# A change to a kernel

A Trainium2 kernel in raw Bass. Each change is traced through the code before it is run; then its result is given, and at the end why.

## The inputs

From the reference program:

~~~python
kernel_name = 'mk_conv_seq_d2_conv_nhwc512_r4_1bac5c'
~~~

The reference program's inputs, by name, type and shape:

~~~text
x: float32 [4, 16, 16, 128]
L0_conv_ln_g: float32 [128]
L0_conv_ln_b: float32 [128]
L0_conv_wq: float32 [128, 128]
L0_conv_bq: float32 [128]
L0_conv_wv: float32 [128, 128]
L0_conv_bv: float32 [128]
L0_conv_dw_w: float32 [128, 1, 7, 7]
L0_conv_dw_b: float32 [128]
L0_conv_pw_w: float32 [2, 128, 1, 1]
L0_conv_mq_w: float32 [128, 128]
L0_conv_mq_b: float32 [128]
L0_conv_mk_w: float32 [128, 128]
L0_conv_mk_b: float32 [128]
L0_conv_mv_w: float32 [128, 128]
L0_conv_mv_b: float32 [128]
L0_conv_mo_w: float32 [128, 128]
L0_conv_mo_b: float32 [128]
L0_conv_mlp_w: float32 [128, 128]
L0_conv_mlp_b: float32 [128]
L1_conv_gn_gamma: float32 [128]
L1_conv_gn_beta: float32 [128]
L1_conv_wq: float32 [128, 128]
L1_conv_bq: float32 [128]
L1_conv_wk: float32 [128, 128]
L1_conv_bk: float32 [128]
L1_conv_wv: float32 [128, 128]
L1_conv_bv: float32 [128]
L1_conv_wo: float32 [128, 128]
L1_conv_bo: float32 [128]
~~~

## The kernel

This version passes the check below. Parts that the changes do not touch are left out, as marked.

~~~python
from contextlib import ExitStack
import concourse.bass as bass
from concourse import mybir
from concourse.alu_op_type import AluOpType as ALU
F32 = mybir.dt.float32
BF16 = mybir.dt.bfloat16
ACT = mybir.ActivationFunctionType
AX = mybir.AxisListType
P = 128
B, H, W, C = 4, 16, 16, 128
HW = H * W
S = HW // P
T = B * S
NH = 8
HD = C // NH
G = 2
PAIRS = NH // 2
KS, R = 7, 2
OH, OW = H // R, W // R
PIX = OH * OW
VW = 2 * HD
LN_EPS, GN_EPS = 1e-5, 1e-6
GROUP = C // 32
PHASES = R * R
BLK = C // PHASES
N_WARM = 8
def kernel_row(shift, phase):
    k = R * shift + phase + KS // 2
    return k if 0 <= k < KS else None
def reach(shift, n):
    return max(0, -shift), min(n, n - shift)
SHIFT_1D = range(-2, 2)
SHIFTS = sorted(((sy, sx) for sy in SHIFT_1D for sx in SHIFT_1D), key=lambda s: s != (0, 0))
WD_CHUNK = 4
PACKS = {
    "early": [("dw_q", len(SHIFTS) * PHASES), ("ln_g", 1), ("ln_b", 1), ("pw", 2), ("dw_b", 1), ("bq", 1), ("mq_b", 1), ("bv", 1),
              ("mk_b", 1), ("mv_b", 1), ("gn_gamma", 1), ("gn_beta", 1), ("bq1", 1), ("bk1", 1), ("bv1", 1), ("mlp_b", 1),
              ("ident32", BLK), ("ident", P), ("wq_conv", C)],
    "fold": [("wqT", C), ("mq_w", C), ("wvT", C), ("mk_w", C), ("mv_w", C)],
    "mid": [("mo_w", C), ("head_of", 2), ("ones_mask", VW), ("grid_x", G * PIX), ("grid_y", S * G * PIX)],
    "late": [("mlp_w", C), ("wv1T", C), ("wo1", C), ("wq1", C), ("wk1", C), ("group_mean", P), ("group_rest", P)],
}
ROWS = ["bq_conv", "ln_b", "mo_b", "bo1"]
def columns(parts):
    at, out = 0, {}
    for name, n in parts:
        out[name] = (at, at + n)
        at += n
    return out, at
PLACE = {pack: columns(parts) for pack, parts in PACKS.items()}
def build(nc, x, early, fold, mid, late, rows, ln_rows, out):
    ctx = ExitStack()
    with ctx:
        def sb(name, shape, dt=F32):
            return ctx.enter_context(nc.sbuf_tensor(name, shape, dt))
        def sem(name):
            return ctx.enter_context(nc.semaphore(name))
        bank0 = ctx.enter_context(nc.psum_tensor("bank0", [P, 512], F32))
        score = ctx.enter_context(nc.psum_tensor("score", [P, PAIRS, 512], F32))
        bank = [bank0] + [score[:, j] for j in range(PAIRS)] + [ctx.enter_context(nc.psum_tensor(f"bank{i}", [P, 512], F32)) for i in range(5, 8)]
        x_hw = sb("x_hw", [P, T, C])
        x_st = sb("x_st", [P, B, S * C])
        packs = {n: sb(f"pack_{n}", [P, PLACE[n][1]]) for n in PACKS}
        row = sb("row", [1, len(ROWS) * C])
        gb = sb("gb", [P, 2 * C])
# ... lines 66 to 71 left out
        def w(name):
            for n, (at, _) in PLACE.items():
                if name in at:
                    return packs[n][:, at[name][0]:at[name][1]]
            raise KeyError(name)
        def r(name):
            i = ROWS.index(name)
            return row[:, i * C:(i + 1) * C]
# ... lines 80 to 101 left out
        x_res = sb("x_res", [P, T, C])
        wd = sb("wd", [P, len(SHIFTS), PHASES, BLK])
        q_conv = sb("q_conv", [P, 2, 2 * OH * G * 2 * OW])
        q_ph = sb("q_ph", [P, 2, PHASES, OH * G * OW])
        o_act = sb("o_act", [P, B, OH, OW])
        qh = sb("qh", [P, T * P])
        tanh = sb("tanh", [P, 2, 2, G * PIX])
# ... lines 109 to 145 left out
        v1 = sb("v1", [P, B, S, C + 1])
        nmax1 = sb("nmax1", [P, T])
        p1 = sb("p1", [P, 2, S, HW])
        p1_t = sb("p1_t", [P, 2, S, S, P])
        rec1 = sb("rec1", [P, T])
        y = sb("y", [P, T, C])
        stages = {
            "loads and constants": """x_in0 x_in1 x_in2 early_in fold_in mid_in late_in rows_in lnrow_in xst_in
                warm_set ones_set consts vblk_set v1ones_set""",
            "norm of x": "stats aggr sdev rstd_ok shift_ok hat_ok hat_a xg_ok xln_ok",
            "folded weights": """colsum_mm colsum_ok qbias_mm qbias_ok foldq_mm m_q_ok cols_ok foldkv_mm m_kv_ok
                fold1_mm w_vo_ok cols1_ok outbias_mm outbias_ok msabias_mm msabias_ok mlpcol_ok mlpw_ok gamma_ok""",
            "convolution": """q_mm q_out wd_ok move_a move_v qph_a qph_v qph_d conv_mm gelu_ok""",
            "sampling": "coord_mm tanh_ok dx_ok dy_ok fx_ok ay_ok hx_ok hy_ok bilin_ok interp_mm sampled_ok sampled_a",
            "queries, keys, values": "qh_mm qh_ok k_mm k_ok kblk_ok kblk_p v_mm v_even v_odd",
            "attention": """s_mm smax_ok ssub_ok pt_mm exp_ok av_mm log_ok inv_ok att_ok msa_mm xres_ok z_ok""",
            "norm of z and MLP": "zst_ok zmv_ok zve_ok zrs_ok zshift_ok zhat_ok zhat_v zr_mm zt_mm zt_ok mlp_mm gel_ok x1t_ok x1rows_mm x1res_ok",
            "group norm": "gst_ok gmv_ok dev_mm dev2_ok gvar_mm gve_ok gmean_ok grs_ok xgn_ok",
            "second attention": """q1_mm k1_mm q1_ok k1_ok v1_mm v1_ok s1_mm nmax1_ok p1_ok p1t0_mm p1t1_mm p1t0_ok p1t1_ok
                av1_mm rec1_ok y_ok y_out""",
        }
        s = {n: sem(n) for group in stages.values() for n in group.split()}
        block = ctx.enter_context(nc.Block())
        x_hw_dram = x.rearrange("b (s p) c -> p b s c", p=P)
        x_st_dram = x.rearrange("b (p s) c -> p b (s c)", s=S)
        out_dram = out.rearrange("b (p s) c -> p b (s c)", s=S)
        def halves(h):
            return slice(4 * h, 4 * h + 4)
        def conv_views(n, g, k):
            sy, sx = SHIFTS[n]
            y0, y1 = reach(sy, OH)
            x0, x1_ = reach(sx, OW)
            src = q_ph[:, g, k].rearrange("p (yb x) -> p yb x", x=OW)[:, G * (y0 + sy):G * (y1 + sy), x0 + sx:x1_ + sx]
            dst = bank[5][k * BLK:(k + 1) * BLK, 0:G * PIX].rearrange("p (yb x) -> p yb x", x=OW)[:, G * y0:G * y1, x0:x1_]
            return src, dst
        GN_SETS = [range(0, 2), range(2, 4)]
        def tile_bank(i):
            return bank[(5, 6, 7, 0)[i % 4]]
        ATT, SUM, MSA = slice(0, P), slice(P, 2 * P), slice(HW + P, HW + 2 * P)
        def value_half(copy, eng, e, g, done):
            h = slice(e * PIX, (e + 1) * PIX)
            eng.wait_ge(s["v_mm"], g + 1)
            eng.wait_ge(s["vblk_set"], 1)
            if g == 1 and e == 1:
                eng.wait_ge(s["k_ok"], 1)
            copy(v_blk[h, 2 * g:2 * g + 2, :, e * HD:(e + 1) * HD].rearrange("p b j d -> p (b j) d"),
                 bank[0][h, 0:G * PAIRS * HD].rearrange("p (n d) -> p n d", d=HD)).then_inc(done, 1)
        V_ACT = 3
        def query_image(b):
            at = HW if b == 1 else 0
            return bank[max(b - 1, 0)][:, at:at + HW]
        def probs_out(copy, eng, b, t):
            eng.wait_ge(s[f"p1t{t}_mm"], b + 1)
            if b >= 2:
                eng.wait_ge(s["av1_mm"], 2 * (b - 2) + t + 1)
            copy(p1_t[:, b % 2, t].rearrange("p j q -> p (j q)"), bank[(2, 0)[t]][:, 0:HW]).then_inc(s[f"p1t{t}_ok"], 1)
        def av_bank(b, t):
            return bank[{(2, 1): 1, (3, 0): 3, (3, 1): 4}.get((b, t), 7)]
        def gn_bank(n):
            return bank[(1, 7)[n]]
        def dev_bank(n):
            return bank[(7, 0)[n]]
        def zt_bank(b):
            return bank[(2, 6, 2, 7)[b]]
        @block.sync
        def _(sp):
            for b in range(G):
                sp.dma_start(x_hw[:, S * b:S * b + S, :], x_hw_dram[:, b]).then_inc(s[f"x_in{b}"], 16)
            sp.dma_start(packs["early"][:, :], early).then_inc(s["early_in"], 16)
            sp.dma_start(row[:, :], rows).then_inc(s["rows_in"], 16)
            sp.dma_start(x_hw[:, halves(1), :].rearrange("p (b s) c -> p b s c", s=S), x_hw_dram[:, G:B]).then_inc(s["x_in2"], 16)
            sp.dma_start(packs["fold"][:, :], fold).then_inc(s["fold_in"], 16)
            sp.dma_start(gb[:, :], ln_rows.partition_broadcast(P)).then_inc(s["lnrow_in"], 16)
            sp.dma_start(packs["mid"][:, :], mid).then_inc(s["mid_in"], 16)
            def move_half(g):
                sp.wait_ge(s["q_out"], G * g + G)
                for f in range(PHASES):
                    for k in range(PHASES):
                        sp.dma_start(q_ph[f * BLK:(f + 1) * BLK, g, k], q_conv[k * BLK:(k + 1) * BLK, g, f * G * PIX:(f + 1) * G * PIX]).then_inc(s["qph_d"], 16)
            move_half(1)
            sp.dma_start(x_st[:, :, :], x_st_dram).then_inc(s["xst_in"], 16)
            sp.dma_start(packs["late"][:, :], late).then_inc(s["late_in"], 16)
            for b in range(B - 1):
                sp.wait_ge(s["y_ok"], 2 * b + 2)
                sp.dma_start(out_dram[:, b, :], y[:, 2 * b:2 * b + 2, :].rearrange("p s c -> p (s c)")).then_inc(s["y_out"], 16)
            for i in (T - 2, T - 1):
                sp.wait_ge(s["y_ok"], i + 1)
                t = i % S
                sp.dma_start(out_dram[:, B - 1, t * C:(t + 1) * C], y[:, i, :]).then_inc(s["y_out"], 16)
            sp.wait_ge(s["y_out"], 16 * (B + 1))
        @block.gpsimd
        def _(pool):
# ... lines 238 to 246 left out
            for n in range(0, len(SHIFTS), WD_CHUNK):
                taps = w("dw_q")[:, n * PHASES:(n + WD_CHUNK) * PHASES]
                pool.tensor_tensor(wd[:, n:n + WD_CHUNK].rearrange("p n k j -> p (n k) j"),
                                   w("ident32").unsqueeze(1).to_broadcast([P, WD_CHUNK * PHASES, BLK]),
                                   taps.unsqueeze(2).to_broadcast([P, WD_CHUNK * PHASES, BLK]), ALU.mult).then_inc(s["wd_ok"], 1)
            def norm_affine(h):
                t = halves(h)
                pool.wait_ge(s["hat_a" if h else "hat_ok"], 4)
                pool.wait_ge(s["lnrow_in"], 16)
                pool.tensor_tensor(x_g[:, t], x_hat[:, t], gb[:, 0:C].unsqueeze(1).to_broadcast([P, 4, C]), ALU.mult).then_inc(s["xg_ok"], 1)
                pool.wait_ge(s["xg_ok"], h + 1)
                pool.tensor_tensor(x_ln[:, t], x_g[:, t], gb[:, C:2 * C].unsqueeze(1).to_broadcast([P, 4, C]), ALU.add).then_inc(s["xln_ok"], 1)
            norm_affine(0)
            norm_affine(1)
            def residual_of_x():
                pool.wait_ge(s["bilin_ok"], G)
                pool.wait_ge(s["msabias_ok"], 1)
                pool.wait_ge(s["xst_in"], 16)
                pool.tensor_tensor(x_res[:, :, :], x_st[:, :, :].rearrange("p b (s c) -> p (b s) c", s=S),
                                   msa_bias[:, :].unsqueeze(1).to_broadcast([P, T, C]), ALU.add).then_inc(s["xres_ok"], 1)
            def key_blocks():
                pool.wait_ge(s["k_ok"], 1)
                pool.wait_ge(s["mid_in"], 16)
                pool.tensor_tensor(k_blk[:, :, G:B].rearrange("p e b q -> p e (b q)"), k_t[:, G:B].rearrange("p b q -> p (b q)").unsqueeze(1).to_broadcast([P, 2, G * PIX]),
                                   w("head_of").unsqueeze(2).to_broadcast([P, 2, G * PIX]), ALU.mult).then_inc(s["kblk_p"], 1)
            def mlp_weights():
                pool.wait_ge(s["late_in"], 16)
                pool.tensor_scalar(mlp_wg[:, :], w("mlp_w"), w("ln_g"), None, ALU.mult).then_inc(s["mlpw_ok"], 1)
            def z_scale(b):
                pool.wait_ge(s["zve_ok"], b + 1)
                pool.tensor_tensor(zrs[:, 2 * b:2 * b + 2], zve[:, 2 * b:2 * b + 2], neg_half[:, 0:2], ALU.pow).then_inc(s["zrs_ok"], 1)
            def gn_pow(n):
                i = slice(GN_SETS[n].start, GN_SETS[n].stop)
                pool.wait_ge(s["gve_ok"], n + 1)
                pool.tensor_tensor(grs[:, i], gve[:, i], neg_half[:, i], ALU.pow).then_inc(s["grs_ok"], 1)
            def weights_scale():
                pool.wait_ge(s["late_in"], 16)
                pool.tensor_scalar(wq1g[:, :], w("wq1"), w("gn_gamma"), None, ALU.mult)
                pool.tensor_scalar(wk1g[:, :], w("wk1"), w("gn_gamma"), None, ALU.mult)
                pool.wait_ge(s["w_vo_ok"], 1)
                pool.tensor_scalar(w_vog[:, :], w_vo[:, :], w("gn_gamma"), None, ALU.mult).then_inc(s["gamma_ok"], 1)
# ... lines 288 to 298 left out
        def _(act):
            act.wait_ge(s["consts"], 1)
            act.activation(scratch[:, 0:1], eps[:, :], ACT.Sqrt)
            act.wait_ge(s["aggr"], 4)
            act.activation(sd[:, halves(0)], mv[:, halves(0), 1], ACT.Sqrt, bias=eps[:, 0:1]).then_inc(s["sdev"], 1)
            act.wait_ge(s["qbias_mm"], 1)
            act.copy(q_bias[:, :].rearrange("c (f s n) -> c f s n", f=PHASES, s=S),
                     bank[5][:, 0:C].rearrange("c (f n) -> c f n", f=PHASES).unsqueeze(2).to_broadcast([P, PHASES, S, C // PHASES])).then_inc(s["qbias_ok"], 1)
            act.wait_ge(s["aggr"], 8)
            act.activation(sd[:, halves(1)], mv[:, halves(1), 1], ACT.Sqrt, bias=eps[:, 0:1]).then_inc(s["sdev"], 1)
            act.wait_ge(s["shift_ok"], 1)
            for i in range(4, T):
                act.activation(x_hat[:, i], x_hw[:, i], ACT.Identity, scale=rstd[:, i:i + 1],
                               bias=shift[:, i - 4:i - 3]).then_inc(s["hat_a"], 1)
            def phases_out(g):
                act.wait_ge(s["move_a"], g + 1)
                act.copy(q_ph[:, g, 0:2].rearrange("p k n -> p (k n)"), bank[3][:, 0:2 * G * PIX]).then_inc(s["qph_a"], 1)
            def gelu_half(g):
                act.wait_ge(s["conv_mm"], g + 1)
                act.activation(o_act[:, 2 * g:2 * g + 2].rearrange("c b y x -> c y b x"),
                               bank[5][:, 0:G * PIX].rearrange("c (y b x) -> c y b x", b=G, x=OW), ACT.Gelu, bias=w("dw_b")).then_inc(s["gelu_ok"], 1)
            def tanh_half(g):
                act.wait_ge(s["coord_mm"], g + 1)
                act.activation(tanh[:, g].rearrange("p d q -> p (d q)"), bank[(1, 0)[g]][:, 0:2 * G * PIX], ACT.Tanh).then_inc(s["tanh_ok"], 1)
            def abs_half(g):
                act.wait_ge(s["dy_ok"], g + 1)
                act.activation(abs_y[:, g], dist_y[:, g].rearrange("p s q -> p (s q)"), ACT.Abs).then_inc(s["ay_ok"], 1)
            def hats_half(g):
                act.wait_ge(s["ay_ok"], g + 1)
                act.activation(hat_y[:, g].rearrange("p s q -> p (s q)"), abs_y[:, g], ACT.Relu, scale=-1.0, bias=1.0).then_inc(s["hy_ok"], 1)
            def fold_kv_out():
                act.wait_ge(s["foldkv_mm"], 1)
                act.copy(m_kv[:, :], bank[7][:, 0:2 * C]).then_inc(s["m_kv_ok"], 1)
            def fold_q_out():
                act.wait_ge(s["foldq_mm"], 1)
                act.copy(m_q[:, :], bank[6][:, 0:C]).then_inc(s["m_q_ok"], 1)
            def fold_columns_out():
                act.wait_ge(s["foldq_mm"], 1)
                for j, name in enumerate(("mq_b", "mk_b", "mv_b")):
                    act.activation(cols[:, j:j + 1], bank[6][:, C + j:C + j + 1], ACT.Identity,
                                   bias=w(name)).then_inc(s["cols_ok"], 1)
            def first_query_out():
                act.wait_ge(s["cols_ok"], 3)
                act.wait_ge(s["qh_mm"], 1)
                act.activation(qh[:, 0:512], bank[4][:, :], ACT.Identity, bias=cols[:, 0:1]).then_inc(s["qh_ok"], 1)
            phases_out(0)
            act.activation(scratch[:, 1:2], eps[:, :], ACT.Gelu)
            gelu_half(0)
            fold_kv_out()
            tanh_half(0)
            fold_q_out()
            abs_half(0)
            hats_half(0)
            fold_columns_out()
            first_query_out()
            value_half(act.copy, act, 1, 0, s["v_odd"])
            gelu_half(1)
            tanh_half(1)
            act.preload_act_table_set("natural_log_exp_and_others")
            def bias_out():
                act.wait_ge(s["msabias_mm"], 1)
                act.copy(msa_bias[:, :], bank[6][:, 0:C]).then_inc(s["msabias_ok"], 1)
                act.activation(mlp_col[:, :], bank[6][:, C:C + 1], ACT.Identity, bias=w("mlp_b")).then_inc(s["mlpcol_ok"], 1)
            def sample_out():
                act.wait_ge(s["interp_mm"], G)
                act.copy(sampled[:, G:B, :].rearrange("p b t -> p (b t)"), bank[0][:, 0:G * PIX]).then_inc(s["sampled_a"], 1)
            def fold_out():
                act.wait_ge(s["fold1_mm"], 1)
                act.copy(w_vo[:, :], bank[5][:, 0:C]).then_inc(s["w_vo_ok"], 1)
                for j, name in enumerate(("bq1", "bk1")):
                    act.activation(cols1[:, j:j + 1], bank[5][:, C + j:C + j + 1], ACT.Identity, bias=w(name)).then_inc(s["cols1_ok"], 1)
            def query_out():
                act.wait_ge(s["qh_mm"], 2)
                act.activation(qh[:, 512:1024], bank[7][:, :], ACT.Identity, bias=cols[:, 0:1]).then_inc(s["qh_ok"], 1)
            def key_out():
                act.wait_ge(s["v_mm"], 2)
                act.activation(k_t[:, G:B, :].rearrange("c b q -> c (b q)"), bank[0][:, G * PIX:2 * G * PIX], ACT.Identity,
                               bias=cols[:, 1:2]).then_inc(s["k_ok"], 1)
            def exp_tile(i):
                act.wait_ge(s["pt_mm"], i + 1)
                if i >= 2:
                    act.wait_ge(s["av_mm"], i - 1)
                act.activation(p_t[:, i % 2].rearrange("p j q -> p (j q)"), tile_bank(i)[:, :], ACT.Exp).then_inc(s["exp_ok"], 1)
            def log_tile(i):
                act.wait_ge(s["av_mm"], i + 1)
                if i >= 2:
                    act.wait_ge(s["inv_ok"], i - 1)
                act.activation(log_sum[:, i % 2], tile_bank(i)[:, SUM], ACT.Ln).then_inc(s["log_ok"], 1)
            def inverse_tile(i):
                act.wait_ge(s["log_ok"], i + 1)
                if i >= 2:
                    act.wait_ge(s["att_ok"], i - 1)
                act.activation(inv_sum[:, i % 2], log_sum[:, i % 2], ACT.Exp, scale=-1.0).then_inc(s["inv_ok"], 1)
            def zhat_image(b):
                act.wait_ge(s["zshift_ok"], b + 1)
                for i in (2 * b, 2 * b + 1):
                    act.activation(z_hat[:, i], z[:, i], ACT.Identity, scale=zrs[:, i:i + 1], bias=z_shift[:, i:i + 1]).then_inc(s["zhat_ok"], 1)
            def zt_image(b):
                act.wait_ge(s["zr_mm"], b + 1)
                act.wait_ge(s["zt_mm"], b + 1)
                act.copy(z_t[:, 2 * b:2 * b + 2, :].rearrange("c s q -> c (s q)"), zt_bank(b)[:, 0:HW]).then_inc(s["zt_ok"], 1)
            def gelu_image(b):
                act.wait_ge(s["mlp_mm"], b + 1)
                act.wait_ge(s["mlpcol_ok"], 1)
                act.activation(gel_t[:, b], bank[3 + b][:, 0:HW], ACT.Gelu, bias=mlp_col[:, :]).then_inc(s["gel_ok"], 1)
            def out_bias_copy():
                act.wait_ge(s["outbias_mm"], 1)
                act.copy(out_bias[:, :], bank[5][:, 0:C]).then_inc(s["outbias_ok"], 1)
            exp_tile(0)
            bias_out()
# ... lines 409 to 413 left out
            key_out()
            value_half(act.copy, act, 1, 1, s["v_odd"])
            value_half(act.copy, act, 0, 1, s["v_odd"])
            log_tile(0)
            inverse_tile(0)
# ... lines 419 to 452 left out
            def value_copy(b):
                act.wait_ge(s["v1_mm"], b + 1)
                act.copy(v1[:, b, :, 0:C], bank[1][:, 0:HW].rearrange("p (s c) -> p s c", s=S)).then_inc(s["v1_ok"], 1)
            def key_image(b):
                act.wait_ge(s["q1_mm"], b + 1)
                act.wait_ge(s["k1_mm"], b + 1)
                act.wait_ge(s["q1_ok"], b + 1)
                act.activation(k1[:, b], bank[3 + b % 2][:, HW:2 * HW], ACT.Identity, bias=cols1[:, 1:2]).then_inc(s["k1_ok"], 1)
            def exp_image(b, tiles=range(S)):
                act.wait_ge(s["nmax1_ok"], b + 1)
                if b >= 2:
                    act.wait_ge(s["p1t1_mm"], b - 1)
                for t in tiles:
                    act.activation(p1[:, b % 2, t], bank[5 + b % 2][:, t * HW:(t + 1) * HW], ACT.Exp,
                                   bias=nmax1[:, 2 * b + t:2 * b + t + 1]).then_inc(s["p1_ok"], 1)
            def probs_image(b, tiles=range(S)):
                for t in tiles:
                    probs_out(act.copy, act, b, t)
            key_image(0)
            value_copy(0)
# ... lines 473 to 493 left out
        def _(dve):
            def project_images(g):
                dve.wait_ge(s["qbias_ok"], 1)
                for b in range(G * g, G * g + G):
                    dve.wait_ge(s["q_mm"], max(b + 1, 2))
                    dve.scalar_tensor_tensor(
                        out=q_conv[:, g].rearrange("c (n b x) -> c n b x", b=G, x=OW)[:, :, b % G], in0=query_image(b).rearrange("c (n x) -> c n x", x=OW), scalar=w("ln_g"),
                        in1=q_bias[:, :].rearrange("c (n x) -> c n x", x=OW),
                        op0=ALU.mult, op1=ALU.add).then_inc(s["q_out"], 1)
            for h in range(2):
                for i in range(4 * h, 4 * h + 4):
# ... lines 505 to 512 left out
                    project_images(0)
                dve.wait_ge(s["sdev"], h + 1)
                dve.reciprocal(rstd[:, halves(h)], sd[:, halves(h)]).then_inc(s["rstd_ok"], 1)
                dve.wait_ge(s["rstd_ok"], h + 1)
                if h == 0:
                    for i in range(4):
                        dve.tensor_scalar(x_hat[:, i], x_hw[:, i], mv[:, i, 0:1], rstd[:, i:i + 1], ALU.subtract, ALU.mult).then_inc(s["hat_ok"], 1)
                    dve.wait_ge(s["colsum_mm"], 1)
                    dve.tensor_copy(colsum[:, :], bank[5][0:1, 0:C]).then_inc(s["colsum_ok"], 1)
                else:
                    dve.scalar_tensor_tensor(out=shift[:, :], in0=mv[:, halves(1), 0], scalar=-1.0, in1=rstd[:, halves(1)],
                                             op0=ALU.mult, op1=ALU.mult).then_inc(s["shift_ok"], 1)
            def phases_out(g):
                dve.wait_ge(s["move_v"], g + 1)
                dve.tensor_copy(q_ph[:, g, 2:4].rearrange("p k n -> p (k n)"), bank[4][:, 0:2 * G * PIX]).then_inc(s["qph_v"], 1)
            phases_out(0)
            project_images(1)
            gx, gy = w("grid_x"), w("grid_y").rearrange("p (s q) -> p s q", s=S)
            scale = (H / R) / 2 * 0.5 * (W - 1)
            def rows_apart(g):
                dve.wait_ge(s["tanh_ok"], g + 1)
                dve.wait_ge(s["mid_in"], 16)
                dve.scalar_tensor_tensor(out=dist_y[:, g], in0=tanh[:, g, 1].unsqueeze(1).to_broadcast([P, S, G * PIX]), scalar=scale,
                                         in1=gy, op0=ALU.mult, op1=ALU.add).then_inc(s["dy_ok"], 1)
            def columns_apart(g):
                dve.wait_ge(s["tanh_ok"], g + 1)
                dve.wait_ge(s["mid_in"], 16)
                dve.scalar_tensor_tensor(out=dist_x[:, g], in0=tanh[:, g, 0], scalar=scale,
                                         in1=gx, op0=ALU.mult, op1=ALU.add).then_inc(s["dx_ok"], 1)
            def falling_side(g):
                dve.wait_ge(s["dx_ok"], g + 1)
                dve.tensor_scalar(falling_x[:, g], dist_x[:, g], -1.0, 1.0, ALU.mult, ALU.add).then_inc(s["fx_ok"], 1)
            def column_hat(g):
                dve.wait_ge(s["fx_ok"], g + 1)
                dve.scalar_tensor_tensor(out=hat_x[:, g], in0=dist_x[:, g], scalar=1.0,
                                         in1=falling_x[:, g], op0=ALU.add, op1=ALU.min).then_inc(s["hx_ok"], 1)
            def bilinear(g):
                dve.wait_ge(s["hx_ok"], g + 1)
                dve.wait_ge(s["hy_ok"], g + 1)
                dve.scalar_tensor_tensor(out=bilin[:, g], in0=hat_x[:, g].unsqueeze(1).to_broadcast([P, S, G * PIX]), scalar=0.0,
                                         in1=hat_y[:, g], op0=ALU.max, op1=ALU.mult).then_inc(s["bilin_ok"], 1)
            def sample_out():
                dve.wait_ge(s["interp_mm"], 1)
                dve.tensor_copy(sampled[:, 0:G, :].rearrange("p b t -> p (b t)"), bank[0][:, 0:G * PIX]).then_inc(s["sampled_ok"], 1)
            def key_block():
                dve.wait_ge(s["k_mm"], 1)
                dve.wait_ge(s["cols_ok"], 3)
                dve.scalar_tensor_tensor(out=k_blk[:, :, 0:G].rearrange("p e b q -> p e (b q)"),
                                         in0=bank[7][:, 0:G * PIX].unsqueeze(1).to_broadcast([P, 2, G * PIX]),
                                         scalar=cols[:, 1:2], in1=w("head_of").unsqueeze(2).to_broadcast([P, 2, G * PIX]),
                                         op0=ALU.add, op1=ALU.mult).then_inc(s["kblk_ok"], 1)
# ... lines 564 to 572 left out
            def max_tile(i):
                dve.wait_ge(s["s_mm"], PAIRS * (i + 1))
                dve.tensor_reduce(smax[:, i % 2].rearrange("p (j e) -> p j e", e=2), scores, AX.X, ALU.max).then_inc(s["smax_ok"], 1)
            def shift_tile(i):
                dve.wait_ge(s["smax_ok"], i + 1)
                if i >= 2:
                    dve.wait_ge(s["pt_mm"], i - 1)
                dve.tensor_tensor(s_sub[:, i % 2].rearrange("p (j e) q -> p j e q", e=2), scores,
                                  smax[:, i % 2].rearrange("p (j e) -> p j e", e=2).unsqueeze(3).to_broadcast([P, PAIRS, 2, PIX]),
                                  ALU.subtract).then_inc(s["ssub_ok"], 1)
            def norm_tile(i):
                dve.wait_ge(s["inv_ok"], i + 1)
                if i >= 2:
                    dve.wait_ge(s["msa_mm"], i - 1)
                dve.tensor_tensor(att_t[:, i % 2], tile_bank(i)[:, ATT], inv_sum[:, i % 2], ALU.mult).then_inc(s["att_ok"], 1)
            def z_tile(i):
                dve.wait_ge(s["msa_mm"], i + 1)
                dve.wait_ge(s["xres_ok"], 1)
                dve.tensor_tensor(z[:, i], tile_bank(i)[:, MSA], x_res[:, i], ALU.add).then_inc(s["z_ok"], 1)
            def z_stats(i):
                dve.wait_ge(s["z_ok"], i + 1)
                dve.bn_stats(zst[:, i], z[:, i]).then_inc(s["zst_ok"], 1)
            def z_aggr(i):
                dve.wait_ge(s["zst_ok"], i + 1)
                dve.bn_aggr(zmv[:, i], zst[:, i]).then_inc(s["zmv_ok"], 1)
            def z_var(b):
                dve.wait_ge(s["zmv_ok"], 2 * b + 2)
                dve.tensor_scalar(zve[:, 2 * b:2 * b + 2], zmv[:, 2 * b:2 * b + 2, 1], LN_EPS, None, ALU.add).then_inc(s["zve_ok"], 1)
            def zhat_image(b):
                dve.wait_ge(s["zrs_ok"], b + 1)
                for i in (2 * b, 2 * b + 1):
                    dve.tensor_scalar(z_hat[:, i], z[:, i], zmv[:, i, 0:1], zrs[:, i:i + 1], ALU.subtract, ALU.mult).then_inc(s["zhat_v"], 1)
            def z_offset(b):
                dve.wait_ge(s["zrs_ok"], b + 1)
                dve.scalar_tensor_tensor(out=z_shift[:, 2 * b:2 * b + 2], in0=zmv[:, 2 * b:2 * b + 2, 0], scalar=-1.0, in1=zrs[:, 2 * b:2 * b + 2],
                                         op0=ALU.mult, op1=ALU.mult).then_inc(s["zshift_ok"], 1)
            def x1_image(b):
                dve.wait_ge(s["gel_ok"], b + 1)
                dve.tensor_tensor(x1_t[:, b], gel_t[:, b], zt_bank(b)[:, HW:2 * HW], ALU.add).then_inc(s["x1t_ok"], 1)
            def x1_residual(b):
                dve.wait_ge(s["x1rows_mm"], b + 1)
                dve.wait_ge(s["outbias_ok"], 1)
                dve.tensor_tensor(x1_res[:, 2 * b:2 * b + 2], bank[3 + b][:, HW:2 * HW].rearrange("p (s c) -> p s c", s=S),
                                  out_bias[:, :].unsqueeze(1).to_broadcast([P, S, C]), ALU.add).then_inc(s["x1res_ok"], 1)
            def gn_stats(b):
                dve.wait_ge(s["x1t_ok"], b + 1)
                dve.bn_stats(gst[:, b], x1_t[:, b]).then_inc(s["gst_ok"], 1)
            def gn_aggr(b):
                dve.wait_ge(s["gst_ok"], b + 1)
                dve.bn_aggr(gmv[:, b], gst[:, b]).then_inc(s["gmv_ok"], 1)
            def gn_square(n):
                dve.wait_ge(s["dev_mm"], n + 1)
                for b in GN_SETS[n]:
                    dve.scalar_tensor_tensor(out=dev2[:, b:b + 1], in0=dev_bank(n)[:, b:b + 1], scalar=dev_bank(n)[:, b:b + 1], in1=gmv[:, b, 1:2],
                                             op0=ALU.mult, op1=ALU.add).then_inc(s["dev2_ok"], 1)
            def gn_mean(n):
                i = slice(GN_SETS[n].start, GN_SETS[n].stop)
                dve.wait_ge(s["dev_mm"], n + 1)
                dve.tensor_tensor(gmean[:, i], gmv[:, i, 0], dev_bank(n)[:, i], ALU.subtract).then_inc(s["gmean_ok"], 1)
            def gn_var(n):
                i = slice(GN_SETS[n].start, GN_SETS[n].stop)
                dve.wait_ge(s["gvar_mm"], n + 1)
                dve.tensor_scalar(gve[:, i], gn_bank(n)[:, i], GN_EPS, None, ALU.add).then_inc(s["gve_ok"], 1)
            def norm_image(b):
                n = b // 2
                dve.wait_ge(s["gmean_ok"], n + 1)
                dve.wait_ge(s["grs_ok"], n + 1)
                dve.tensor_scalar(x_gn[:, b], x1_t[:, b], gmean[:, b:b + 1], grs[:, b:b + 1],
                                  ALU.subtract, ALU.mult).then_inc(s["xgn_ok"], 1)
            def query_out(b):
                dve.wait_ge(s["q1_mm"], b + 1)
                dve.wait_ge(s["k1_mm"], b + 1)
                dve.wait_ge(s["cols1_ok"], 2)
                dve.tensor_scalar(q1[:, b], bank[3 + b % 2][:, 0:HW], cols1[:, 0:1], C ** -0.5, ALU.add, ALU.mult).then_inc(s["q1_ok"], 1)
            def max_image(b):
                t = slice(2 * b, 2 * b + 2)
                dve.wait_ge(s["s1_mm"], b + 1)
                dve.tensor_reduce(nmax1[:, t], bank[5 + b % 2][:, :].rearrange("p (t m) -> p t m", t=2), AX.X, ALU.max,
                                  negate=True).then_inc(s["nmax1_ok"], 1)
            def finish_tile(b, t):
                i = 2 * b + t
                dve.wait_ge(s["x1res_ok"], b + 1)
                dve.wait_ge(s["av1_mm"], i + 1 if b >= 2 else 2 * b + 2)
                dve.reciprocal(rec1[:, i:i + 1], av_bank(b, t)[:, t * HW + C:t * HW + C + 1]).then_inc(s["rec1_ok"], 1)
                dve.wait_ge(s["rec1_ok"], i + 1)
                dve.scalar_tensor_tensor(out=y[:, i], in0=av_bank(b, t)[:, t * HW:t * HW + C], scalar=rec1[:, i:i + 1], in1=x1_res[:, i],
                                         op0=ALU.mult, op1=ALU.add).then_inc(s["y_ok"], 1)
            def finish_image(b):
                for t in range(S):
                    finish_tile(b, t)
# ... lines 663 to 768 left out
        def _(pe):
            def mm(o, l, r_, start=True, stop=True, **k):
                return pe.matmul(o, l, r_, start=start, stop=stop, **k)
            def keep_warm(n, at=4):
                for _ in range(n):
                    mm(bank[at][:, :], warm[:, :], warm[:, :].unsqueeze(1).to_broadcast([P, 4, P]))
            pe.wait_ge(s["warm_set"], 1)
            keep_warm(N_WARM)
            pe.wait_ge(s["ones_set"], 1)
            pe.wait_ge(s["early_in"], 16)
            mm(bank[5][0:1, 0:C], ones_col[:, :], w("wq_conv")).then_inc(s["colsum_mm"], 1)
            keep_warm(2)
            def move_half(g):
                pe.wait_ge(s["q_out"], G * g + G)
                if g == 1:
                    pe.wait_ge(s["qph_a"], 1)
                    pe.wait_ge(s["qph_v"], 1)
                src = q_conv[:, g].rearrange("c (f yb x) -> c f yb x", f=PHASES, x=OW)
                for k in range(PHASES):
                    at = (k % 2) * G * PIX
                    for f in range(PHASES):
                        m = mm(bank[3 + k // 2][f * BLK:(f + 1) * BLK, at:at + G * PIX].rearrange("p (yb x) -> p yb x", x=OW),
                               w("ident")[:, k * BLK:(k + 1) * BLK], src[:, f])
                    if k == 1:
                        m.then_inc(s["move_a"], 1)
                    if k == 3:
                        m.then_inc(s["move_v"], 1)
            def conv_half(g, first, last):
                if first == 0:
                    if g == 0:
                        pe.wait_ge(s["qph_a"], 1)
                        pe.wait_ge(s["qph_v"], 1)
                    else:
                        pe.wait_ge(s["qph_d"], 16 * PHASES * PHASES)
                    if g == 1:
                        pe.wait_ge(s["gelu_ok"], 1)
                for n in range(first, last):
                    if g == 0 and (n == 0 or n % WD_CHUNK == 0):
                        pe.wait_ge(s["wd_ok"], n // WD_CHUNK + 1)
                    for k in range(PHASES):
                        src, dst = conv_views(n, g, k)
                        m = mm(dst, wd[:, n, k], src, start=(n == 0), stop=(n == len(SHIFTS) - 1), skip_group_check=True)
                if last == len(SHIFTS):
                    m.then_inc(s["conv_mm"], 1)
            def fold_keys():
                a0 = PLACE["fold"][0]["mk_w"][0]
                pe.wait_ge(s["fold_in"], 16)
                mm(bank[7][:, 0:2 * C], w("wvT"), packs["fold"][:, a0:a0 + 2 * C]).then_inc(s["foldkv_mm"], 1)
            def fold_query():
                pe.wait_ge(s["fold_in"], 16)
                mm(bank[6][:, 0:C], w("wqT"), w("mq_w"))
                mm(bank[6][:, C:C + 1], w("mq_w"), w("bq"))
                mm(bank[6][:, C + 1:C + 2], w("mk_w"), w("bv"))
                mm(bank[6][:, C + 2:C + 3], w("mv_w"), w("bv")).then_inc(s["foldq_mm"], 1)
            for i in range(T):
                b, t = divmod(i, S)
                if i == 3:
                    pe.wait_ge(s["colsum_ok"], 1)
                    pe.wait_ge(s["rows_in"], 16)
                    mm(bank[5][:, 0:C], r("ln_b"), colsum[:, :], stop=False)
                    mm(bank[5][:, 0:C], ones_row[:, :], r("bq_conv"), start=False).then_inc(s["qbias_mm"], 1)
                if i == 4:
                    keep_warm(2)
                    move_half(0)
                    fold_query()
                if i < 4:
                    pe.wait_ge(s["hat_ok"], i + 1)
                else:
                    pe.wait_ge(s["hat_a"], i - 3)
                o = query_image(b).rearrange("c (f s n) -> c f s n", f=PHASES, s=S)[:, :, t]
                m = mm(o, x_hat[:, i], w("wq_conv"))
                if t == S - 1:
                    m.then_inc(s["q_mm"], 1)
            def query_half(h):
                pe.wait_ge(s["m_q_ok"], 1)
                pe.wait_ge(s["xln_ok"], h + 1)
                if h == 0:
                    pe.wait_ge(s["qph_v"], 1)
                else:
                    pe.wait_ge(s["kblk_ok"], 1)
                mm(bank[(4, 7)[h]][:, :], m_q[:, :], x_ln[:, halves(h), :].rearrange("p t c -> p (t c)")).then_inc(s["qh_mm"], 1)
            def coord_half(g):
                pe.wait_ge(s["gelu_ok"], g + 1)
                if g == 0:
                    pe.wait_ge(s["q_out"], B)
                if g == 1:
                    pe.wait_ge(s["v_even"], 1)
                    pe.wait_ge(s["v_odd"], 1)
                for d in range(2):
                    m = mm(bank[(1, 0)[g]][:, d * G * PIX:(d + 1) * G * PIX], w("pw")[:, 1 - d:2 - d].to_broadcast([P, P]),
                           o_act[:, 2 * g:2 * g + 2].rearrange("c b y x -> c (b y x)"))
                m.then_inc(s["coord_mm"], 1)
            def residual_bias():
                pe.wait_ge(s["cols_ok"], 3)
                pe.wait_ge(s["mid_in"], 16)
                pe.wait_ge(s["late_in"], 16)
                mm(bank[6][:, C:C + 1], w("mlp_w"), w("ln_b"))
                mm(bank[6][:, 0:C], cols[:, 2:3].to_broadcast([P, P]), w("mo_w"), stop=False)
            def residual_row():
                mm(bank[6][:, 0:C], ones_row[:, :], r("mo_b"), start=False).then_inc(s["msabias_mm"], 1)
            def fold_second():
                pe.wait_ge(s["late_in"], 16)
                pe.wait_ge(s["z_ok"], 1)
                mm(bank[5][:, 0:C], w("wv1T"), w("wo1"))
                mm(bank[5][:, C:C + 1], w("wq1"), w("gn_beta"))
                mm(bank[5][:, C + 1:C + 2], w("wk1"), w("gn_beta")).then_inc(s["fold1_mm"], 1)
            def sample_half(g):
                pe.wait_ge(s["bilin_ok"], g + 1)
                if g == 1:
                    pe.wait_ge(s["tanh_ok"], G)
                for b in range(G):
                    for t in range(S):
                        for e in range(2):
                            m = mm(bank[0][e * PIX:(e + 1) * PIX, b * PIX:(b + 1) * PIX], bilin[:, g, t, b * PIX:(b + 1) * PIX],
                                   x_hw[:, 2 * (G * g + b) + t].rearrange("p (t e) -> p t e", e=2)[:, :, e],
                                   start=(t == 0), stop=(t == S - 1))
                m.then_inc(s["interp_mm"], 1)
            def key_half(g):
                pe.wait_ge(s["sampled_a" if g else "sampled_ok"], 1)
                pe.wait_ge(s["m_kv_ok"], 1)
                mm(bank[(7, 0)[g]][:, g * G * PIX:(g + 1) * G * PIX], m_kv[:, 0:C], sampled[:, 2 * g:2 * g + 2, :].rearrange("p b t -> p (b t)")).then_inc(s["k_mm"], 1)
            def values_half(g):
                pe.wait_ge(s["sampled_a" if g else "sampled_ok"], 1)
                pe.wait_ge(s["m_kv_ok"], 1)
                for b in range(G):
                    for e in range(2):
                        m = mm(bank[0][e * PIX:(e + 1) * PIX, b * PIX:(b + 1) * PIX], sampled[:, G * g + b],
                               m_kv[:, C:2 * C].rearrange("p (j e d) -> p j e d", j=PAIRS, e=2)[:, :, e])
                m.then_inc(s["v_mm"], 1)
            def score_tile(i):
                b = i // S
                pe.wait_ge(s["kblk_ok" if b < G else "kblk_p"], 1)
                if i % 4 == 0:
                    pe.wait_ge(s["qh_ok"], i // 4 + 1)
                if i >= 1:
                    pe.wait_ge(s["ssub_ok"], i)
                for j in range(PAIRS):
                    h = slice(j * 2 * HD, (j + 1) * 2 * HD)
                    mm(bank[1 + j][:, 0:2 * PIX], qh[h, i * P:(i + 1) * P], k_blk[h, :, b],
                       tile_position=(j * 2 * HD, 0)).then_inc(s["s_mm"], 1)
            def transpose_scores(i):
                pe.wait_ge(s["ssub_ok"], i + 1)
                if i == 0:
                    pe.wait_ge(s["gelu_ok"], G)
                if i == 1:
                    pe.wait_ge(s["mlpcol_ok"], 1)
# ... lines 915 to 923 left out
                for j in range(PAIRS):
                    m = pe.transpose(tile_bank(i)[:, j * P:(j + 1) * P],
                                     s_sub[:, i % 2, 2 * j:2 * j + 2].rearrange("p h q -> p (h q)"), w("ident"))
                m.then_inc(s["pt_mm"], 1)
            def value_tile(i):
                b = i // S
                pe.wait_ge(s["exp_ok"], i + 1)
                if b < G:
                    pe.wait_ge(s["v_even"], 1)
                    pe.wait_ge(s["v_odd"], 1)
                else:
                    pe.wait_ge(s["v_odd"], V_ACT)
                pe.wait_ge(s["mid_in"], 16)
                for at, stationary in ((ATT, v_blk[:, b]), (SUM, None)):
                    for j in range(PAIRS):
                        v = w("ones_mask") if stationary is None else stationary[:, j]
                        m = mm(tile_bank(i)[j * VW:(j + 1) * VW, at], v, p_t[:, i % 2, j])
                m.then_inc(s["av_mm"], 1)
            def out_project(i):
                pe.wait_ge(s["att_ok"], i + 1)
                mm(tile_bank(i)[:, MSA], att_t[:, i % 2], w("mo_w")).then_inc(s["msa_mm"], 1)
            def zt_bank_free(b):
                if b == 0:
                    pe.wait_ge(s["ssub_ok"], T)
                elif b == 1:
                    pe.wait_ge(s["z_ok"], 3 * S)
                elif b == 2:
                    pe.wait_ge(s["x1t_ok"], 1)
                else:
                    pe.wait_ge(s["dev2_ok"], G)
                    pe.wait_ge(s["gmean_ok"], 1)
            def z_transpose(b):
                pe.wait_ge(s["z_ok"], 2 * b + 2)
                zt_bank_free(b)
                for t in range(S):
                    m = pe.transpose(zt_bank(b)[:, HW + t * P:HW + (t + 1) * P], z[:, 2 * b + t], w("ident"))
                m.then_inc(s["zr_mm"], 1)
            def zhat_transpose(b):
                if b < 3:
                    pe.wait_ge(s["zhat_ok"], 2 * b + 2)
                else:
                    pe.wait_ge(s["zhat_v"], S)
                zt_bank_free(b)
                for t in range(S):
                    m = pe.transpose(zt_bank(b)[:, t * P:(t + 1) * P], z_hat[:, 2 * b + t], w("ident"))
                m.then_inc(s["zt_mm"], 1)
            def mlp_image(b):
                pe.wait_ge(s["zt_ok"], b + 1)
                pe.wait_ge(s["mlpw_ok"], 1)
                if b < 2:
                    pe.wait_ge(s["ssub_ok"], T)
                else:
                    pe.wait_ge(s["x1t_ok"], b - 1)
                    pe.wait_ge(s["outbias_ok"], 1)
                mm(bank[3 + b][:, 0:HW], mlp_wg[:, :], z_t[:, 2 * b:2 * b + 2, :].rearrange("c s q -> c (s q)")).then_inc(s["mlp_mm"], 1)
            N = len(SHIFTS)
# ... lines 980 to 1037 left out
            def x1_transpose(b):
                pe.wait_ge(s["x1t_ok"], b + 1)
                for t in range(S):
                    m = pe.transpose(bank[3 + b][:, HW + t * P:HW + (t + 1) * P], x1_t[:, b, t * P:(t + 1) * P], w("ident"))
                m.then_inc(s["x1rows_mm"], 1)
            def gn_apart(n):
                i = slice(GN_SETS[n].start, GN_SETS[n].stop)
                pe.wait_ge(s["gmv_ok"], i.stop)
                if n == 0:
                    pe.wait_ge(s["z_ok"], T - 1)
                else:
                    pe.wait_ge(s["x1t_ok"], B)
                    pe.wait_ge(s["z_ok"], T)
                mm(dev_bank(n)[:, i], w("group_rest"), gmv[:, i, 0]).then_inc(s["dev_mm"], 1)
            def gn_spread(n):
                i = slice(GN_SETS[n].start, GN_SETS[n].stop)
                pe.wait_ge(s["dev2_ok"], i.stop)
                pe.wait_ge(s["gmean_ok"], n + 1)
                if n == 0:
                    pe.wait_ge(s["ssub_ok"], T)
                mm(gn_bank(n)[:, i], w("group_mean"), dev2[:, i]).then_inc(s["gvar_mm"], 1)
            def project_ready(b):
                pe.wait_ge(s["xgn_ok"], b + 1)
                pe.wait_ge(s["gamma_ok"], 1)
                if b < 2:
                    pe.wait_ge(s["x1res_ok"], b + 1)
                else:
                    pe.wait_ge(s["q1_ok"], b - 1)
                    pe.wait_ge(s["k1_ok"], b - 1)
            def project_q(b):
                project_ready(b)
                mm(bank[3 + b % 2][:, 0:HW], wq1g[:, :], x_gn[:, b]).then_inc(s["q1_mm"], 1)
            def project_k(b):
                project_ready(b)
                mm(bank[3 + b % 2][:, HW:2 * HW], wk1g[:, :], x_gn[:, b]).then_inc(s["k1_mm"], 1)
            def project_v(b):
                pe.wait_ge(s["xgn_ok"], b + 1)
                pe.wait_ge(s["gamma_ok"], 1)
                if b == 0:
                    pe.wait_ge(s["gve_ok"], 1)
                else:
                    pe.wait_ge(s["v1_ok"], b)
                for t in range(S):
                    m = mm(bank[1][:, t * C:(t + 1) * C], x_gn[:, b, t * P:(t + 1) * P], w_vog[:, :])
                m.then_inc(s["v1_mm"], 1)
            def score_image(b):
                pe.wait_ge(s["q1_ok"], b + 1)
                pe.wait_ge(s["k1_ok"], b + 1)
                if b < 2:
                    pe.wait_ge(s["x1res_ok"], b + 3)
                else:
                    pe.wait_ge(s["p1_ok"], 2 * (b - 1))
                for t in range(S):
                    m = mm(bank[5 + b % 2][:, t * HW:(t + 1) * HW], q1[:, b, t * P:(t + 1) * P], k1[:, b])
                m.then_inc(s["s1_mm"], 1)
            def transpose_tile(b, t):
                pe.wait_ge(s["p1_ok"], 2 * b + t + 1)
                if b >= 1:
                    pe.wait_ge(s[f"p1t{t}_ok"], b)
                elif t == 0:
                    pe.wait_ge(s["x1t_ok"], 3)
                else:
                    pe.wait_ge(s["dev2_ok"], B)
                    pe.wait_ge(s["gmean_ok"], 2)
                for j in range(S):
                    m = pe.transpose(bank[(2, 0)[t]][:, j * P:(j + 1) * P], p1[:, b % 2, t, j * P:(j + 1) * P], w("ident"))
                m.then_inc(s[f"p1t{t}_mm"], 1)
            def transpose_image(b):
                for t in range(S):
                    transpose_tile(b, t)
# ... lines 1108 to 1122 left out
            def value_image(b):
                for t in range(S):
                    value_rows(b, t)
            def output_bias():
                pe.wait_ge(s["z_ok"], T - 3)
                mm(bank[5][:, 0:C], w("bv1").to_broadcast([P, P]), w("wo1"), stop=False)
                mm(bank[5][:, 0:C], w("gn_beta").to_broadcast([P, P]), w_vo[:, :], start=False, stop=False)
                mm(bank[5][:, 0:C], ones_row[:, :], r("bo1"), start=False).then_inc(s["outbias_mm"], 1)
# ... lines 1131 to 1189 left out
def kernel(**inputs):
# ... lines 1191 to 1207 left out
    const["grid_x"] = (np.tile(centre, G * OH)[None, :] - (p % W)[:, None]).astype(f32)
    const["grid_y"] = np.concatenate([np.tile(np.repeat(centre, OW), G)[None, :] - (t * (P // W) + p // W)[:, None]
# ... lines 1210 to 1240 left out
    args = [nc.dram_tensor(n, a.shape, mybir.dt.from_np(a.dtype), kind="ExternalInput").ap() for n, a in arrays.items()]
    out = nc.dram_tensor("out", (B, HW, C), F32, kind="ExternalOutput").ap()
# ... lines 1243 to 1246 left out
~~~

## The check

Each version is built for the chip and then run in the instruction-level simulator with its race detector on. The run must end, and the outputs must be finite and agree with the reference within bounds. A version can fail by a data race, a semaphore race, a deadlock, NaN or inf, wrong values, a read of memory that it has not written, or a refusal by the build. The simulator fills memory that was never written with NaN and refuses most reads of bytes that still belong to an earlier tile.

## Change 1, to the kernel above

~~~diff
--- before.py
+++ after.py
@@ -155,7 +155,7 @@
             "norm of x": "stats aggr sdev rstd_ok shift_ok hat_ok hat_a xg_ok xln_ok",
             "folded weights": """colsum_mm colsum_ok qbias_mm qbias_ok foldq_mm m_q_ok cols_ok foldkv_mm m_kv_ok
                 fold1_mm w_vo_ok cols1_ok outbias_mm outbias_ok msabias_mm msabias_ok mlpcol_ok mlpw_ok gamma_ok""",
-            "convolution": """q_mm q_out wd_ok move_a move_v qph_a qph_v qph_d conv_mm gelu_ok""",
+            "convolution": """q_mm q_out wd_ok qph_d conv_mm gelu_ok""",
             "sampling": "coord_mm tanh_ok dx_ok dy_ok fx_ok ay_ok hx_ok hy_ok bilin_ok interp_mm sampled_ok sampled_a",
             "queries, keys, values": "qh_mm qh_ok k_mm k_ok kblk_ok kblk_p v_mm v_even v_odd",
             "attention": """s_mm smax_ok ssub_ok pt_mm exp_ok av_mm log_ok inv_ok att_ok msa_mm xres_ok z_ok""",
@@ -216,12 +216,13 @@
             sp.dma_start(x_hw[:, halves(1), :].rearrange("p (b s) c -> p b s c", s=S), x_hw_dram[:, G:B]).then_inc(s["x_in2"], 16)
             sp.dma_start(packs["fold"][:, :], fold).then_inc(s["fold_in"], 16)
             sp.dma_start(gb[:, :], ln_rows.partition_broadcast(P)).then_inc(s["lnrow_in"], 16)
-            sp.dma_start(packs["mid"][:, :], mid).then_inc(s["mid_in"], 16)
             def move_half(g):
                 sp.wait_ge(s["q_out"], G * g + G)
                 for f in range(PHASES):
                     for k in range(PHASES):
                         sp.dma_start(q_ph[f * BLK:(f + 1) * BLK, g, k], q_conv[k * BLK:(k + 1) * BLK, g, f * G * PIX:(f + 1) * G * PIX]).then_inc(s["qph_d"], 16)
+            move_half(0)
+            sp.dma_start(packs["mid"][:, :], mid).then_inc(s["mid_in"], 16)
             move_half(1)
             sp.dma_start(x_st[:, :, :], x_st_dram).then_inc(s["xst_in"], 16)
             sp.dma_start(packs["late"][:, :], late).then_inc(s["late_in"], 16)
@@ -310,9 +311,6 @@
             for i in range(4, T):
                 act.activation(x_hat[:, i], x_hw[:, i], ACT.Identity, scale=rstd[:, i:i + 1],
                                bias=shift[:, i - 4:i - 3]).then_inc(s["hat_a"], 1)
-            def phases_out(g):
-                act.wait_ge(s["move_a"], g + 1)
-                act.copy(q_ph[:, g, 0:2].rearrange("p k n -> p (k n)"), bank[3][:, 0:2 * G * PIX]).then_inc(s["qph_a"], 1)
             def gelu_half(g):
                 act.wait_ge(s["conv_mm"], g + 1)
                 act.activation(o_act[:, 2 * g:2 * g + 2].rearrange("c b y x -> c y b x"),
@@ -341,7 +339,6 @@
                 act.wait_ge(s["cols_ok"], 3)
                 act.wait_ge(s["qh_mm"], 1)
                 act.activation(qh[:, 0:512], bank[4][:, :], ACT.Identity, bias=cols[:, 0:1]).then_inc(s["qh_ok"], 1)
-            phases_out(0)
             act.activation(scratch[:, 1:2], eps[:, :], ACT.Gelu)
             gelu_half(0)
             fold_kv_out()
@@ -522,10 +519,6 @@
                 else:
                     dve.scalar_tensor_tensor(out=shift[:, :], in0=mv[:, halves(1), 0], scalar=-1.0, in1=rstd[:, halves(1)],
                                              op0=ALU.mult, op1=ALU.mult).then_inc(s["shift_ok"], 1)
-            def phases_out(g):
-                dve.wait_ge(s["move_v"], g + 1)
-                dve.tensor_copy(q_ph[:, g, 2:4].rearrange("p k n -> p (k n)"), bank[4][:, 0:2 * G * PIX]).then_inc(s["qph_v"], 1)
-            phases_out(0)
             project_images(1)
             gx, gy = w("grid_x"), w("grid_y").rearrange("p (s q) -> p s q", s=S)
             scale = (H / R) / 2 * 0.5 * (W - 1)
@@ -778,28 +771,9 @@
             pe.wait_ge(s["early_in"], 16)
             mm(bank[5][0:1, 0:C], ones_col[:, :], w("wq_conv")).then_inc(s["colsum_mm"], 1)
             keep_warm(2)
-            def move_half(g):
-                pe.wait_ge(s["q_out"], G * g + G)
-                if g == 1:
-                    pe.wait_ge(s["qph_a"], 1)
-                    pe.wait_ge(s["qph_v"], 1)
-                src = q_conv[:, g].rearrange("c (f yb x) -> c f yb x", f=PHASES, x=OW)
-                for k in range(PHASES):
-                    at = (k % 2) * G * PIX
-                    for f in range(PHASES):
-                        m = mm(bank[3 + k // 2][f * BLK:(f + 1) * BLK, at:at + G * PIX].rearrange("p (yb x) -> p yb x", x=OW),
-                               w("ident")[:, k * BLK:(k + 1) * BLK], src[:, f])
-                    if k == 1:
-                        m.then_inc(s["move_a"], 1)
-                    if k == 3:
-                        m.then_inc(s["move_v"], 1)
             def conv_half(g, first, last):
                 if first == 0:
-                    if g == 0:
-                        pe.wait_ge(s["qph_a"], 1)
-                        pe.wait_ge(s["qph_v"], 1)
-                    else:
-                        pe.wait_ge(s["qph_d"], 16 * PHASES * PHASES)
+                    pe.wait_ge(s["qph_d"], 16 * PHASES * PHASES * (g + 1))
                     if g == 1:
                         pe.wait_ge(s["gelu_ok"], 1)
                 for n in range(first, last):
@@ -829,7 +803,6 @@
                     mm(bank[5][:, 0:C], ones_row[:, :], r("bq_conv"), start=False).then_inc(s["qbias_mm"], 1)
                 if i == 4:
                     keep_warm(2)
-                    move_half(0)
                     fold_query()
                 if i < 4:
                     pe.wait_ge(s["hat_ok"], i + 1)
@@ -843,7 +816,7 @@
                 pe.wait_ge(s["m_q_ok"], 1)
                 pe.wait_ge(s["xln_ok"], h + 1)
                 if h == 0:
-                    pe.wait_ge(s["qph_v"], 1)
+                    pe.wait_ge(s["conv_mm"], 1)
                 else:
                     pe.wait_ge(s["kblk_ok"], 1)
                 mm(bank[(4, 7)[h]][:, :], m_q[:, :], x_ln[:, halves(h), :].rearrange("p t c -> p (t c)")).then_inc(s["qh_mm"], 1)
~~~

### Trace

1. The hunks, in order.
   - Semaphore table: `move_a`, `move_v`, `qph_a`, `qph_v` are removed. `qph_d` stays.
   - SP: `move_half(0)` is added before `move_half(1)`, and the `mid` load now stands between them. Touches `q_ph[:, 0]`, `q_conv[:, 0]`, `qph_d`, `mid_in`.
   - ACT: `phases_out(g)` and its call are removed (bank 3, `q_ph[:, 0, 0:2]`).
   - DVE: `phases_out(g)` and its call are removed (bank 4, `q_ph[:, 0, 2:4]`).
   - PE: `move_half` is removed. `conv_half` now waits `qph_d >= 16 * PHASES * PHASES * (g + 1)`.
   - PE loop: the `move_half(0)` call at `i == 4` goes.
   - PE `query_half(0)`: the wait changes from `qph_v >= 1` to `conv_mm >= 1`.

2. Does the DMA copy give the same contents as the old matmul move? PHASES = 4, BLK = 32, G*PIX = 128. The old product put, for each k and f, rows `k*32:(k+1)*32` of `q_conv` (selected by `ident` columns) and columns `f*128:(f+1)*128` into partitions `f*32:(f+1)*32`, phase k. The DMA is `q_ph[f * BLK:(f + 1) * BLK, g, k]` from `q_conv[k * BLK:(k + 1) * BLK, g, f * G * PIX:(f + 1) * G * PIX]`. Trip f=0,k=0: partitions 0:32 from 0:32, columns 0:128. Middle trip f=1,k=2: partitions 32:64, phase 2, from partitions 64:96, columns 128:256. Last f=3,k=3: 96:128 from 96:128, columns 384:512. Both sides are 32 by 128 with partition in dim 0, and both are SBUF. All of `q_ph[:, 0]` is covered once. Contents and bounds agree.

3. Are the DMA sources written first? `move_half(0)` waits `q_out >= 2`. `project_images(0)` runs b=0 and b=1 and increments `q_out` once each, in DVE order, so 2 means that `q_conv[:, 0]` is written. For g=1 the wait is `q_out >= 4`. Closed by `sp.wait_ge(s["q_out"], G * g + G)`.

4. Can SP now stall something it needs? Before `move_half(0)`, SP has issued x_in0, x_in1, early, rows, x_in2, fold and lnrow. `q_out = 2` needs `q_mm = 2` and `qbias_ok`, which need `colsum_mm` (early), `rows_in`, x images 0 and 1 and the `hat_ok` chain. DVE statistics of the second half need x_in2, already issued. None needs `mid`. The users of `mid_in` on DVE are `rows_apart` and `columns_apart`, after `project_images(1)` and `tanh_ok`, later than `q_out = 2`. No cycle there.

5. Does `query_half(0)` waiting `conv_mm >= 1` close a cycle with ACT? It also waits `m_q_ok`, set in `fold_q_out`, which follows `gelu_half(0)` and `tanh_half(0)` on ACT. `gelu_half(0)` already waits `conv_mm >= 1`. So `m_q_ok` implies the new condition, and the new wait adds no constraint. The PE call order is in lines left out, but a call before the end of `conv_half(0)` would have hung before as well.

6. The waits that went with the removed blocks. Bank 4 was read by the DVE `phases_out`; now only `keep_warm` on PE writes it before `query_half(0)`, and matmuls start and complete in program order. Bank 3 has no early reader left. Bank 5 is the real case: the ACT `q_bias` copy reads `bank[5][:, 0:C]`, and `conv_half(0)` overwrites columns 0:128. Formerly `qph_a` ordered this. Now every `qph_d` increment comes from a DMA issued after `q_out >= 2`, and `project_images(0)` starts with `dve.wait_ge(s["qbias_ok"], 1)`. That orders the read before the write. The DVE copy of `colsum` precedes it through `colsum_ok`.

7. DVE neighbours: with `phases_out(0)` gone, `project_images(1)` follows the `shift` instruction. It reads banks 1 and 2 after `q_mm` 3 and 4 and writes `q_conv[:, 1]`, which is not read by the half-0 DMAs. No overlap. Whether left-out lines still name the removed semaphores cannot be seen; the printed ones do not.

8. The `qph_d` counts. `move_half(0)` issues 4*4 = 16 DMAs at +16, total 256. `move_half(1)` issues 16 more, total 512. `conv_half(0)` waits 256, `conv_half(1)` waits 512. The totals match, so no shortage. The question is whether 256 can be reached with increments of half 1 while some of half 0 are missing.

9. What holds back `move_half(1)`? Only `q_out >= 4` and SP issue order. SP has no wait on `qph_d` anywhere. `q_out` 3 and 4 come from `project_images(1)`, which waits `q_mm` 3 and 4; those come from the PE loop at i=5 and i=7. That loop stands before the conv section, and the loop's trips 4 to 7 wait only on `hat_a`. So `q_out` can reach 4 without any half-0 DMA having landed, and without PE having passed the `qph_d >= 256` wait. SP then issues the half-1 DMAs with half 0 possibly still in flight.

10. Could queue order save it? The Trainium skill's DMA page states that completion is not FIFO per issuing engine, and that two DMAs in flight on one semaphore can fill each other's count. Here a 32-partition copy runs on 16 engines, each posting +1 on its own. An engine that runs ahead can post increments for half-1 copies while another still owes increments for half 0. Example: 255 increments of half 0 plus one of half 1 give 256, and one engine's partitions of the last half-0 copy are not in place. `mid` lies between, with its own semaphore, and orders nothing.

11. Was this present before? Previously `qph_d` had only half 1, 16 copies, and its one wait was at 256, the full total, so every increment was required. The printed `y_out` wait is likewise at its full total of 80, and x loads consumed separately have `x_in0`, `x_in1`, `x_in2`. The intermediate wait at 256 of 512 is new.

12. Consequence: `conv_half(0)` may read `q_ph[:, 0]` while a DMA writes it, a data race hanging on the same fault. In likely timing half 0 lands well ahead, because the half-1 issue waits on DVE work, so values may even be right. The fault that is independent of timing is the wait that increments of both halves can meet, with half-1 increments unordered against it.

13. Weighing: contents, bounds, banks and deadlock close by steps 2 to 7. The open fault is `pe.wait_ge(s["qph_d"], 256)` on a semaphore that 32 mutually unordered DMAs raise. A race detector should report it as a semaphore race; the memory race on `q_ph` is the second candidate. A pass remains possible if the detector treats copies of one queue as completing in order.

Verdict before the run: it fails with a semaphore race (chance of passing: 14 in 100).

### Result

The version failed with a semaphore race.

~~~text
SemaphoreRace: PE (I-781) waits for semaphore $146 qph_d >= 256, which can be met by SP (I-60) (incremented it to 16), SP (I-61) (incremented it to 32), SP (I-62) (incremented it to 48), SP (I-63) (incremented it to 64), SP (I-64) (incremented it to 80), SP (I-65) (incremented it to 96), SP (I-66) (incremented it to 112), SP (I-67) (incremented it to 128), SP (I-68) (incremented it to 144), SP (I-69) (incremented it to 160), SP (I-70) (incremented it to 176), SP (I-71) (incremented it to 192), SP (I-72) (incremented it to 208), SP (I-73) (incremented it to 224), SP (I-74) (incremented it to 240), SP (I-75) (incremented it to 256) and also by SP (I-63) (incremented it to 64), SP (I-64) (incremented it to 80), SP (I-65) (incremented it to 96), SP (I-66) (incremented it to 112), SP (I-67) (incremented it to 128), SP (I-68) (incremented it to 144), SP (I-69) (incremented it to 160), SP (I-70
~~~

## Trying a fix

Steps 8 to 10 found it: PE I-781 is the g=0 wait of `conv_half`. I-60 to I-75 are half 0's 16 copies; the second list, cut after I-70, starts at I-63, so half-1 copies must replace the missing ones. Half 1's increments must follow the counted 256; an SP wait orders them in one line.

~~~diff
--- before.py
+++ after.py
@@ -224,4 +224,5 @@
             move_half(0)
             sp.dma_start(packs["mid"][:, :], mid).then_inc(s["mid_in"], 16)
+            sp.wait_ge(s["qph_d"], 16 * PHASES * PHASES)
             move_half(1)
             sp.dma_start(x_st[:, :, :], x_st_dram).then_inc(s["xst_in"], 16)
~~~

With SP holding `move_half(1)` until 256, only half 0 can supply that count, and PE's 512 needs all 32 copies. No cycle arises: half 0 is already issued and needs nothing after the new wait, and `mid` stays ahead of it. The `x_st` and `late` loads now also follow half 0's landing, which does not depend on them. A second fault from the removed ACT or DVE waits, hidden in left-out lines, is the main remaining risk. Chance of passing: 90 in 100.

The patched version passed the check.

The pass confirms that holding half 1's copies until `qph_d` reaches 256 clears the race, with no second fault showing in the check; the patched version was not run on a chip. The patch cures the fault but adds more order than it needs: half 1's copies can no longer overlap half 0's, and the `x_st` and `late` loads wait too.

## Why change 1 failed

The rule that decides the case is in the Trainium skill's DMA page: completion is not FIFO per issuing engine, and two DMAs in flight on one semaphore can fill each other's count. Before the change `qph_d` counted half 1 alone, and half 0 reached `q_ph` through matmuls into banks 3 and 4 and the ACT and DVE copies out of them, which raised `qph_a` and `qph_v`. By the same rule a chip is exposed: `conv_half(0)` could read stale `q_ph[:, 0]`.

The trace in hindsight. The verdict before the run was right, by the real cause; steps 8 to 10 decided it.

Step 9 has one false statement, "trips 4 to 7 wait only on `hat_a`". Trip 4 also calls `fold_query()`, which waits `fold_in >= 16`. The conclusion stands, since that load does not depend on `qph_d`.

Step 4's account of the DVE statistics rests partly on left-out lines. Step 12's "lands well ahead" is a guess, not run.

The result settles step 13's doubt whether the detector takes copies of one queue as completing in order: it does not. In the patched version PE's wait is still at half the final total, but it is safe because half 1's increments are ordered after the ones it counts.

To carry over. When a change adds a second batch of DMAs to an existing completion semaphore, check each wait below the final total: if an increment of the later batch is ordered neither after that wait nor after the increments that it counts, that wait does not identify the earlier batch.
